# Gated relational message passing with layer norm and a dense eight-expert mixture

A Trainium2 kernel in raw Bass, and a series of changes to it. Each change is traced through the code, then its result is given.

The first block builds tables, normalises parameters and computes for each superblock of 512 edges a base node and a window offset `base_i` into `agg`; `flag` is raised if an edge falls outside its 64-node window or the offset range. If it is raised `general` runs, otherwise `fast` does, and the check's edges keep inside the windows. In the fast loop the GpSimd queue gathers rows, the vector engine multiplies them and builds one-hots, the tensor engine sums them into `PA` and turns the sums into `PT`, and `sb_add` adds them to a 64-column window of `agg`. Once per group of 256 nodes the scalar engine copies the front of `agg` to `aT`, shifts `agg` left by `T` and drains the `Z` banks, while the tensor engine runs the dense layers and experts. Semaphores such as `added`, `tr_done`, `z_full` and `z_free` order the engines.

## The inputs

The reference program's inputs, by name, type and shape:

~~~text
x: float32 [6250, 256]
src: int32 [100000]
dst: int32 [100000]
edge_type_500: int32 [100000]
L0_gnn_relation_emb: float32 [500, 256]
L0_gnn_msg_w: float32 [4, 64, 64]
L0_gnn_msg_b: float32 [4, 64]
L0_gnn_upd_w: float32 [4, 64, 64]
L0_gnn_upd_b: float32 [4, 64]
L0_gnn_gate_w: float32 [1, 256]
L0_gnn_gate_b: float32 [1]
L0_ffn_Wr: float32 [256, 8]
L0_ffn_br: float32 [8]
L0_ffn_W1: float32 [8, 256, 256]
L0_ffn_b1: float32 [8, 256]
L0_ffn_g1: float32 [8, 256]
L0_ffn_be1: float32 [8, 256]
L0_ffn_m1: float32 [8, 256]
L0_ffn_v1: float32 [8, 256]
L0_ffn_W2: float32 [8, 256, 256]
L0_ffn_b2: float32 [8, 256]
L0_ffn_g2: float32 [8, 256]
L0_ffn_be2: float32 [8, 256]
L0_ffn_m2: float32 [8, 256]
L0_ffn_v2: float32 [8, 256]
L0_ffn_Wo: float32 [8, 256, 256]
L0_ffn_bo: float32 [8, 256]
~~~

## The kernel

This version passes the check below. Parts that the changes do not touch are left out, as marked.

~~~python
from contextlib import ExitStack
import numpy as np
import concourse.bass as bass
from concourse import mybir
P = 128
D = 256
DX = 260
NE = 8
W = 64
SB = 4
GT = 2
GS = 8
LEAD = 4
LN_EPS = 1e-5
BN_EPS = 1e-3
NEG = ((0, 3), (1, 2), (2, 3))
def sizes(n, e):
    nt = -(-n // P)
    ng = -(-nt // GT)
    nsb = GS * (ng - 2) + GS + LEAD
    assert nt == GT * (ng - 1) + 1 and 0 <= nsb * SB * P - e, (nt, ng, nsb, e)
    return nt, ng, nsb
def build(nc, a, out, n, e, nrel):
    fp32, f32r, i32, bf16 = mybir.dt.float32, mybir.dt.float32r, mybir.dt.int32, mybir.dt.bfloat16
    ALU, ACT, AX = mybir.AluOpType, mybir.ActivationFunctionType, mybir.AxisListType
    NT, NG, NSB = sizes(n, e)
    NB = NSB * SB
    NBI = NB + GS * SB
    NP = NT * P
    RT = nrel // 4
    T = GT * P
    AW = 3 * T
    NW = T // W
    HB = max(h for h in range(1, 17) if NB % (2 * h) == 0)
    ds = bass.ds
    htab = nc.dram_tensor("h_table", [NP, DX], fp32, kind="Internal").ap()
    rtab = nc.dram_tensor("r_table", [nrel + 1, DX], fp32, kind="Internal").ap()
    ctx = ExitStack()
    with ctx:
        def sb(name, shape, dt=fp32):
            return ctx.enter_context(nc.sbuf_tensor(name, shape, dt))
        def sem(name):
            return ctx.enter_context(nc.semaphore(name))
# ... lines 44 to 47 left out
        def sb0(name, shape, dt=fp32):
            return early.enter_context(nc.sbuf_tensor(name, shape, dt))
        w1, w2, wo = (sb(x, [P, NE, 2, D]) for x in ("w1", "w2", "wo"))
        H = sb("H", [P, 4, SB * DX])
        R = sb("R", [P, 2, SB * DX])
# ... lines 53 to 57 left out
        S = sb("S", [P, 2, SB, W], f32r)
# ... lines 59 to 67 left out
        UT = sb("UT", [P, 2, D])
# ... lines 69 to 128 left out
        def bank(name):
            return ctx.enter_context(nc.psum_tensor(name, [P, 512], fp32))
        Z = [bank(f"z{i}") for i in range(4)]
        Y = [bank("y0"), bank("y1")]
        PA = bank("pa")
        PT = bank("pt")
# ... lines 135 to 149 left out
        HIT = NB // (2 * HB)
        assert HIT * 2 * HB == NB
        XC = 7
        NC = NT // XC if NT % XC == 0 else 1
        XN = NT // NC
        with nc.Block() as block:
# ... lines 156 to 191 left out
            def _(pool):
                pool.iota(iota_f, pattern=[[1, P]], base=0, channel_multiplier=0,
                          allow_small_or_imprecise_dtypes=True).then_inc(iotas, 1)
                pool.iota(iota_cb, pattern=[[1, P], [0, HB]], base=0, channel_multiplier=0,
                          allow_small_or_imprecise_dtypes=True).then_inc(iotas, 1)
                pool.memset(ident[:, :], 0.0).then_inc(pool_own, 1)
                pool.wait_ge(pool_own, 1)
                pool.affine_select(out=ident[:, :], in_=ident[:, :], compare_op=ALU.not_equal, fill=1.0,
                                   base=0, pattern=[[-1, P]], channel_multiplier=1).then_inc(consts, 1)
                pool.memset(xall[:, :, D:DX], 0.0).then_inc(pool_own, 1)
                pool.wait_ge(pool_own, 2)
# ... lines 203 to 208 left out
                def link(ins):
                    own[0] += 1
                    ins.then_inc(act_own, 1)
                    act.wait_ge(act_own, own[0])
# ... lines 213 to 227 left out
                act.wait_ge(ds_in, 1)
                nc.scalar.activation(dsr, dsr, ACT.Sqrt).then_inc(ds_sd, 1)
                act.wait_ge(bn_in, 1)
                nc.scalar.activation(bns[:, :, 0, :], bns[:, :, 0, :], ACT.Sqrt).then_inc(bn_sd, 1)
            @block.tensor
            def _(pe):
                pe.wait_ge(oh_lo_done, 1)
                with pe.Fori(0, HIT) as i:
                    for h in range(2):
                        pe.wait_ge(oh_lo_done, i * 2 + h + 2)
                        for b in range(HB):
                            last = pe.matmul(Y[0][:, 0:NT], oh_lo[h][:, :, b], oh_hi[h][:, :, b],
                                             start=False, stop=True, skip_group_check=True)
                        last.then_inc(oh_used, 1)
                pe.wait_ge(base_row, 1)
                pe.matmul(PA[:, 0:NSB], ones0, dloc[0:1, 0:NB:SB],
                          start=True, stop=True).then_inc(base_mm, 1)
                pe.wait_ge(cl_ready, 1)
                for m in range(2):
                    for k in range(2):
                        pe.matmul(Z[1][:, m * D:(m + 1) * D], km[:, k, m * P:(m + 1) * P], UT[:, k, :],
                                  start=k == 0, stop=k == 1)
                for k in range(2):
                    last = pe.matmul(Y[1][0:1, 0:D], mb[:, k:k + 1], UT[:, k, :], start=k == 0, stop=k == 1)
                last.then_inc(w2_mm, 1)
            @block.vector
            def _(dve):
                own = [0]
                def link(ins):
                    own[0] += 1
                    ins.then_inc(z_dve, 1)
                    dve.wait_ge(z_dve, own[0])
                v = nc.vector
                dve.wait_ge(ld_rel, 48)
                for k in range(4):
                    link(v.tensor_tensor(rprod[0:RT, :], rel[0:RT, k, :], gwb[0:RT, :], ALU.mult))
                    link(v.reduce_sum(gate[0:RT, k:k + 1], rprod[0:RT, :], AX.X))
                v.tensor_scalar(gate[0:RT, :], gate[0:RT, :], gbc[0:RT, :], None, ALU.add).then_inc(gsum, 1)
                dve.wait_ge(ld_idx, 16)
                dve.wait_ge(iotas, 2)
                v.memset(ones0, 1.0)
                v.tensor_copy(iota_w[:, :], iota_f[:, 0:W])
                v.memset(zrow, 0.0).then_inc(z_row, 1)
                v.tensor_scalar(lo_i, src[:, 0:NB], P - 1, None, ALU.bitwise_and)
                link(v.tensor_scalar(hi_i, src[:, 0:NB], 7, None, ALU.logical_shift_right))
                v.tensor_copy(lo_b, lo_i)
                v.tensor_copy(hi_b, hi_i).then_inc(bins, 1)
# ... lines 275 to 290 left out
                dve.wait_ge(ld_bn, 16)
                v.tensor_scalar(bns[:, :, 0, :], bn[:, :, 4, :], BN_EPS, None, ALU.add).then_inc(bn_in, 1)
                dve.wait_ge(ds_sd, 1)
                link(v.reciprocal(dsr, dsr))
# ... lines 295 to 305 left out
                dve.wait_ge(gexp, 1)
                link(v.tensor_scalar(egate[0:RT, :], egate[0:RT, :], 1.0, None, ALU.add))
                link(v.reciprocal(gate[0:RT, :], egate[0:RT, :]))
                link(v.memset(rext[0:RT, :, D:DX], 0.0))
# ... lines 310 to 316 left out
                link(v.tensor_tensor(bns[:, :, 0, :], bns[:, :, 0, :], bn[:, :, 1, :], ALU.mult))
                link(v.tensor_tensor(bns[:, :, 1, :], bn[:, :, 0, :], bn[:, :, 3, :], ALU.subtract))
                link(v.tensor_tensor(bns[:, :, 1, :], bns[:, :, 1, :], bns[:, :, 0, :], ALU.mult))
                link(v.tensor_tensor(bns[:, :, 1, :], bns[:, :, 1, :], bn[:, :, 2, :], ALU.add))
                dve.wait_ge(ld_cl, 64)
                for b, q in NEG:
                    kb = km[(b % 2) * 64:(b % 2) * 64 + 64, b // 2, q * 64:q * 64 + 64]
                    v.tensor_scalar(kb, kb, -1.0, None, ALU.mult)
                    us = UT[(q % 2) * 64:(q % 2) * 64 + 64, q // 2, b:D:4]
                    last = v.tensor_scalar(us, us, -1.0, None, ALU.mult)
                last.then_inc(cl_ready, 1)
                dve.wait_ge(ld_dst, 16)
                v.memset(dloc[:, NB:NB + SB], 0.0)
                v.tensor_copy(dloc[:, 0:NB], dst_i).then_inc(base_row, 1)
                dve.wait_ge(base_row, 1)
                tmp = hflat[:, 0:NB]
                viol = hflat[:, NB:2 * NB]
                link(v.memset(tmp, 0.0))
                for g in range(NG - 2):
                    lo = (GS * (g + 1) + LEAD - 1) * SB
                    hi = (GS * (g + 2) + LEAD - 1) * SB if g < NG - 3 else NB
                    link(v.memset(tmp[:, lo:hi], float(T * (g + 1))))
                link(v.tensor_tensor(viol, tmp, dloc[:, 0:NB], ALU.subtract))
                link(v.tensor_scalar(col, viol[0:1, 0:NB:SB], -1.0, 0.0, ALU.mult, ALU.max))
                v.tensor_scalar(base_i, col, float(AW - W), None, ALU.min)
                link(v.tensor_scalar(tmp, viol, -1.0, float(W - AW), ALU.mult, ALU.add))
                link(v.tensor_tensor(viol, viol, tmp, ALU.max))
                dve.wait_ge(base_mm, 1)
                link(v.tensor_tensor(dloc[:, 0:NB].rearrange("p (s b) -> p s b", b=SB),
                                     dloc[:, 0:NB].rearrange("p (s b) -> p s b", b=SB),
                                     PA[:, 0:NSB].unsqueeze(2).to_broadcast([P, NSB, SB]), ALU.subtract))
                link(v.tensor_scalar(tmp, dloc[:, 0:NB], -1.0, None, ALU.mult))
                link(v.tensor_tensor(viol, viol, tmp, ALU.max))
                link(v.tensor_scalar(tmp, dloc[:, 0:NB], float(1 - W), None, ALU.add))
                link(v.tensor_tensor(viol, viol, tmp, ALU.max))
                v.reduce_max(flag[:, 0:1], viol, AX.X).then_inc(flag_in, 1)
                dve.wait_ge(flag_all, 1)
                v.tensor_copy(flag_i[:, :], flag[0:1, 1:2])
                dve.wait_ge(w2_mm, 1)
                v.tensor_copy(W2T[:, :, :], Z[1][:, :].rearrange("p (k d) -> p k d", k=2))
                link(v.memset(umb[:, :], 0.0))
                v.tensor_copy(umb[0:1, :], Y[1][0:1, 0:D])
                v.tensor_copy(sel[:, :], ident[0:2, 1:2])
                dve.wait_ge(tab_h, 16 * NC)
                v.memset(agg[:, :, :], 0.0)
                v.tensor_copy(idx[:, 0, 0, :], src[:, (GS + LEAD + 0 * GS // 2) * SB:(GS + LEAD + 1 * GS // 2) * SB])
                v.tensor_copy(idx[:, 1, 0, :], src[:, (GS + LEAD + 1 * GS // 2) * SB:(GS + LEAD + 2 * GS // 2) * SB])
                dve.wait_ge(ld_typ, 16)
                v.tensor_copy(idx[:, 0, 1, :], typ[:, (GS + LEAD + 0 * GS // 2) * SB:(GS + LEAD + 1 * GS // 2) * SB])
                link(v.tensor_copy(idx[:, 1, 1, :], typ[:, (GS + LEAD + 1 * GS // 2) * SB:(GS + LEAD + 2 * GS // 2) * SB]))
        early.close()
        Xh = sb("Xh", [P, 2, SB * DX], f32r)
# ... lines 369 to 372 left out
        gath = [sem(f"gathered{i}") for i in range(4)]
        prod, s_ready, mm_done, p_evac, tr_done, added, idx_ok, idx_put = (sem(x) for x in
            ("products", "onehots", "window_sums", "sums_copied", "sums_turned", "sums_added", "idx_used", "idx_put"))
        x_loaded, xg_free, z_full, z_free, y_full, y_free, hg_ready, at_ready = (sem(x) for x in
            ("x_loaded", "xg_free", "z_full", "z_free", "y_full", "y_free", "hg_ready", "at_ready"))
        dd_in, dd_sd, var_in, var_sd, sm_in, sm_exp, wg_ready, wT_ready, out_ready, out_stored = (sem(x) for x in
            ("dd_in", "dd_sd", "var_in", "var_sd", "sm_in", "sm_exp", "wg_ready", "wT_ready", "out_ready", "out_stored"))
# ... lines 380 to 383 left out
        ZF = 4 + 4 * NE
        YF = 1 + GT + 1 + GT // 2 * (NE + 2)
        POS = ["A", "B1", "s0", "s2", "s3", "s5", "s6", "s8"]
        assert len(POS) == GS
        HG = GS // 2
        def jn(J, d):
            return J + d
        def wait(eng, s, J, v):
            if isinstance(v, int) and v <= 0:
                return
            eng.wait_ge(s, v)
        def fill_no(J, j, d=0):
            if isinstance(J, int):
                return 128 * ((J + d) // 4 + 1)
            return (J - j) * 32 + 128 * ((j + d) // 4 + 1)
        def sb_pool(pool, J, j, cols):
            wait(pool, lo_done, J, J - 3)
            wait(pool, prod, J, J - 1)
            pool.sem_inc(issued, 1)
            for b in range(SB):
                for tab, dst_, ix in ((rtab, R[:, j % 2, b * DX:(b + 1) * DX], cols(1, b)),
                                      (htab, H[:, j % 4, b * DX:(b + 1) * DX], cols(0, b))):
                    pool.indirect_dma_start(out=dst_, out_offset=None, in_=tab,
                                            in_offset=bass.IndirectOffsetOnAxis(ap=ix, axis=0)).then_inc(gath[j % 4], 16)
        def sb_product(dve, J, j):
            dve.wait_ge(gath[j % 4], fill_no(J, j))
            nc.vector.tensor_tensor(H[:, j % 4, :], H[:, j % 4, :], R[:, j % 2, :], ALU.mult).then_inc(prod, 1)
            wait(dve, mm_done, J, J - 1)
            nc.vector.tensor_tensor(
                S[:, j % 2, :, :], dloc[:, ds(J * SB, SB)].unsqueeze(2).to_broadcast([P, SB, W]),
                iota_w[:, :].unsqueeze(1).to_broadcast([P, SB, W]), ALU.is_equal).then_inc(s_ready, 1)
        def split_hi(act, J, j):
            act.wait_ge(prod, J + 1)
            wait(act, mm_done, J, J - 1)
            nc.scalar.activation(Xh[:, j % 2, :], H[:, j % 4, :], ACT.Copy).then_inc(hi_done, 1)
        def split_lo(dve, J, j):
            dve.wait_ge(hi_done, J + 1)
            nc.vector.tensor_tensor(Xl[:, j % 2, :], H[:, j % 4, :], Xh[:, j % 2, :].bitcast(fp32), ALU.subtract).then_inc(lo_done, 1)
        def sb_add(dve, J, j):
            if isinstance(J, int) and J < 0:
                return
            at = dve.value_load(base_i[0:1, ds(J, 1)], min_val=0, max_val=AW - W)
            wait(dve, added, J, J)
            dve.wait_ge(tr_done, J + 1)
            w_ = aggT[:, :, ds(at, W)]
            nc.vector.tensor_tensor(w_, w_, PT[:, 0:2 * W].rearrange("p (k w) -> p k w", k=2), ALU.add)
            c_ = aggC[:, ds(at, W)]
            nc.vector.tensor_tensor(c_, c_, PT[0:2, 2 * W:3 * W], ALU.add).then_inc(added, 1)
        def sb_dve(dve, J, j):
            sb_product(dve, J + 1, j + 1)
            sb_add(dve, J - 1, j - 1)
            split_lo(dve, J + 1, j + 1)
        def sb_turn(pe, J, j):
            if isinstance(J, int) and J < 0:
                return
            pe.wait_ge(p_evac, J + 1)
            wait(pe, added, J, J)
            pe.sem_inc(turning, 1)
            for k, (lo, hi) in enumerate(((0, P), (P, D), (D, D + 2))):
                last = pe.transpose(PT[0:hi - lo, k * W:(k + 1) * W], Psb[:, j % 2, lo:hi], ident[0:W, 0:W])
            last.then_inc(tr_done, 1)
        def sb_pe(pe, J, j):
            sb_turn(pe, J - 1, j - 1)
            pe.wait_ge(s_ready, J + 1)
            wait(pe, p_evac, J, J)
            pe.wait_ge(lo_done, J + 1)
            for b in range(SB):
                for x in (Xh, Xl):
                    last = pe.matmul(PA[0:W, 0:D + 2], S[:, j % 2, b, :], x[:, j % 2, b * DX:b * DX + D + 2],
                                     start=b == 0 and x is Xh, stop=b == SB - 1 and x is Xl)
            last.then_inc(mm_done, 1)
        def sb_act(act, J, j):
            split_hi(act, J + 1, j + 1)
            act.wait_ge(mm_done, J + 1)
            wait(act, tr_done, J, J - 1)
            nc.scalar.activation(Psb[:, j % 2, 0:D + 2], PA[0:W, 0:D + 2], ACT.Copy).then_inc(p_evac, 1)
        def none(pos):
            pass
        def grp_sp(sp, g, nt, nxt):
            if nxt:
                sp.wait_ge(xg_free, g + 1)
                load_x(sp, g + 1, nxt)
            sp.wait_ge(out_ready, g + 1)
            if isinstance(g, int) and nt < GT:
                rows = n - g * T
                sp.dma_start(out[g * T:n, :], acc[0:rows, 0, :]).then_inc(out_stored, 16)
            else:
                sp.dma_start(out[ds(g * T, T), :].rearrange("(t p) d -> p t d", p=P), acc[:, :, :]).then_inc(out_stored, 16)
        def load_x(sp, g, nt):
            sp.dma_start(xg[:, 0:nt, :], a["x"][ds(g * T, nt * P), :].rearrange("(t p) d -> p t d", p=P)).then_inc(x_loaded, 16)
        class Fill:
            def __init__(self, g, per, banks, first=0):
                assert per % banks == 0
                self.base, self.n, self.banks = g * per, first, banks
            def take(self):
                self.n += 1
                return (self.n - 1) % self.banks, self.base + self.n
        def turn(pe, z, nt, ready):
            pe.wait_ge(hg_ready, ready)
            for k in range(2):
                i, no = z.take()
                pe.wait_ge(z_free, no)
                for t in range(nt):
                    last = pe.transpose(Z[i][:, t * P:(t + 1) * P], hg[:, t, k * P:(k + 1) * P], ident[:, :])
                last.then_inc(z_full, 1)
            return no
        def grp_pe(pe, g, nt, hook, nxt):
            z, y = Fill(g, ZF, 4, 2), Fill(g, YF, 2)
            N = nt * P
            pe.wait_ge(at_ready, g + 1)
            i, no = y.take()
            pe.wait_ge(y_free, no)
            for t in range(nt):
                last = pe.matmul(Y[i][:, t:t + 1], aC[:, t * P:(t + 1) * P], sel[:, :], start=True, stop=True)
            last.then_inc(y_full, 1)
            hook("A")
            pe.wait_ge(z_free, z.base + 2 + 4)
            for t in range(nt):
                i, no = y.take()
                pe.wait_ge(y_free, no)
                c = slice(t * P, (t + 1) * P)
                pe.matmul(Y[i][:, 0:D], hT[:, 0, c], UT[:, 0, :], start=True, stop=False)
                pe.matmul(Y[i][:, 0:D], hT[:, 1, c], UT[:, 1, :], start=False, stop=True)
                pe.matmul(Y[i][:, D:2 * D], aT[:, 0, c], W2T[:, 0, :], start=True, stop=False)
                pe.matmul(Y[i][:, D:2 * D], aT[:, 1, c], W2T[:, 1, :], start=False, stop=False)
                pe.matmul(Y[i][:, D:2 * D], aC[:, c], umb[:, :], start=False, stop=True).then_inc(y_full, 1)
            hook("B1")
            zno = turn(pe, z, nt, g * 2 + 2)
            pe.wait_ge(z_free, zno + 4)
            i, no = y.take()
            pe.wait_ge(y_free, no)
            for t in range(nt):
                c = slice(t * P, (t + 1) * P)
                o = Y[i][:, t * NE:(t + 1) * NE]
                pe.matmul(o, hT[:, 0, c], wr[:, 0, :], start=True, stop=False)
                last = pe.matmul(o, hT[:, 1, c], wr[:, 1, :], start=False, stop=True)
            last.then_inc(y_full, 1)
            done1, done2 = {}, {}
            def layer(wt, x, e_, done, need):
                for m in range(2):
                    i, no = z.take()
                    pe.wait_ge(z_free, no)
                    if need is not None and m == 0:
                        pe.wait_ge(z_free, need + 4)
                    for k in range(2):
                        last = pe.matmul(Z[i][:, 0:N], wt[:, e_, k, m * P:(m + 1) * P], x[:, k, 0:N], start=k == 0, stop=k == 1)
                    last.then_inc(z_full, 1)
                    done[e_] = no
            for s in range(NE + 2):
# ... lines 533 to 546 left out
                if s > 1:
                    e_ = s - 2
                    pe.wait_ge(z_free, done2[e_] + 4)
                    for hf in range((nt + 1) // 2):
                        i, no = y.take()
# ... lines 552 to 566 left out
        def grp_act(act, g, nt, hook, agg_wait, nxt, col0=0, shift=False):
            z = Fill(g, ZF, 4, 2)
            N = nt * P
            s_ = nc.scalar
            def drain(dst_, f, wide=N):
                i, no = z.take()
                act.wait_ge(z_full, no)
                f(dst_, Z[i][:, 0:wide]).then_inc(z_free, 1)
            def copy(o, i_):
                return s_.activation(o, i_, ACT.Copy)
            act.wait_ge(*agg_wait)
            copy(aT[:, :, 0:N], aggT[:, :, col0:col0 + N])
            copy(aC[:, 0:N], aggC[:, col0:col0 + N]).then_inc(at_ready, 1)
            if shift:
                act.wait_ge(at_ready, g + 1)
                copy(agg[:, :, 0:T], agg[:, :, T:2 * T]).then_inc(shifted, 1)
                act.wait_ge(shifted, g * 3 + 1)
                copy(agg[:, :, T:2 * T], agg[:, :, 2 * T:3 * T]).then_inc(shifted, 1)
                act.wait_ge(shifted, g * 3 + 2)
                copy(agg[:, :, 2 * T:3 * T], zeros[:, :, :]).then_inc(shifted, 1)
            act.wait_ge(dd_in, g + 1)
            s_.activation(dd[:, 0:nt], dd[:, 0:nt], ACT.Sqrt).then_inc(dd_sd, 1)
            hook("A")
            act.wait_ge(var_in, g + 1)
            s_.activation(rs[:, 0:nt], rs[:, 0:nt], ACT.Sqrt).then_inc(var_sd, 1)
            for k in range(2):
                drain(hT[:, k, 0:N], copy)
            hook("B1")
            act.wait_ge(sm_in, g + 1)
            s_.activation(wg[:, 0:nt, :], wg[:, 0:nt, :], ACT.Exp).then_inc(sm_exp, 1)
            def layer(l, e_, o):
                for m in range(2):
                    c = e_ * 2 + m
                    drain(o[:, m, 0:N], lambda d_, i_: s_.activation(
                        d_, i_, ACT.Relu, bias=bns[:, l, 1, c:c + 1], scale=bns[:, l, 0, c:c + 1]))
            for s in range(NE + 2):
                if s < NE:
                    layer(0, s, h1[:, s % 2, :, :])
                if 0 < s <= NE:
                    layer(1, s - 1, h2[:, (s - 1) % 2, :, :])
                if s == NE and nxt:
                    N = nxt * P
                    for k in range(2):
                        drain(hT[:, k, 0:N], copy, N)
                hook(f"s{s}")
        def norm_x(dve, g, nt, link):
            v = nc.vector
            v.tensor_copy(gm[:, 0, 0:nt], mean[:, ds(g * GT, nt)])
            link(v.tensor_copy(gm[:, 1, 0:nt], rstd[:, ds(g * GT, nt)]))
            dve.wait_ge(x_loaded, g * 16 + 16)
            for t in range(nt):
                last = v.tensor_scalar(hg[:, t, :], xg[:, t, :], gm[:, 0, t:t + 1], gm[:, 1, t:t + 1], ALU.add, ALU.mult)
            last.then_inc(hg_ready, 1)
            dve.wait_ge(hg_ready, g * 2 + 1)
            link(v.tensor_tensor(xg[:, 0:nt, :], xg[:, 0:nt, :], ub_all[:, :].unsqueeze(1).to_broadcast([P, nt, D]), ALU.add))
        def grp_dve(dve, g, nt, hook, own, g0, per, nxt, shift=False):
            y = Fill(g, YF, 2)
            v = nc.vector
            count = [0]
            base = (g - g0) * per
            def mark(ins):
                count[0] += 1
                ins.then_inc(own, 1)
                return count[0]
            def since(c):
                dve.wait_ge(own, base + c)
            def link(ins):
                since(mark(ins))
            def full():
                i, no = y.take()
                dve.wait_ge(y_full, no)
                return Y[i]
# ... lines 639 to 649 left out
            for t in range(nt):
                b = full()
                link(v.scalar_tensor_tensor(out=acc[:, t, :], in0=b[:, D:2 * D], scalar=dd[:, t:t + 1], in1=xg[:, t, :],
                                            op0=ALU.mult, op1=ALU.add))
                v.tensor_tensor(acc[:, t, :], acc[:, t, :], b[:, 0:D], ALU.add).then_inc(y_free, 1)
            v.sem_inc(xg_free, 1)
            dve.wait_ge(y_free, y.base + y.n + 2)
            for t in range(nt):
                m_ = mark(v.bn_stats(st[:, t, :], acc[:, t, :]))
# ... lines 659 to 662 left out
            since(m_)
            v.tensor_scalar(rs[:, 0:nt], mv[:, 0:nt, 1:2].rearrange("p t o -> p (t o)"), LN_EPS, None, ALU.add).then_inc(var_in, 1)
            dve.wait_ge(var_sd, g + 1)
            link(v.reciprocal(rs[:, 0:nt], rs[:, 0:nt]))
# ... lines 667 to 686 left out
            for s in range(NE + 2):
                if s == 2:
                    for hf in range((nt + 1) // 2):
# ... lines 690 to 692 left out
                        last.then_inc(y_free, 1)
                    dve.wait_ge(y_free, y.base + y.n + 2)
                    dve.sem_inc(wT_ready, 1)
                if s > 1:
# ... lines 697 to 711 left out
            for hf in range((nt + 1) // 2):
                b = full()
                w_ = min(nt - 2 * hf, 2) * D
                o = acc[:, 2 * hf:min(nt, 2 * hf + 2), :].rearrange("p t d -> p (t d)")
                v.tensor_tensor(o, o, b[:, 0:w_], ALU.add).then_inc(y_free, 1)
            dve.wait_ge(y_free, y.base + y.n + 2)
            dve.sem_inc(out_ready, 1)
            assert not nxt or count[0] == per, count[0]
        PER = 1 + GT + 2 * GT + 1 + 5 + 2 + GT // 2 * NE
        SCAN = NSB * NW
        def each_group(eng, scan, emit):
            with eng.Fori(0, NG - 2) as g:
                scan(g)
                emit(g, GT, 0, GT)
            for i in range(2):
                scan(NG - 2 + i)
                emit(NG - 2 + i, (GT, 1)[i], 1, (1, 0)[i])
        def branches(eng, fast, general):
            broken = eng.value_load(flag_i[0:1, 0:1], min_val=-NP, max_val=NP)
            with eng.If(broken > 0):
                general()
            with eng.Else():
                fast()
        with nc.Block() as block:
            @block.sync
            def _(sp):
                load_x(sp, 0, GT)
                sp.sem_inc(out_stored, 16)
                with sp.Fori(0, NG - 2) as g:
                    grp_sp(sp, g, GT, GT)
                grp_sp(sp, NG - 2, GT, 1)
                grp_sp(sp, NG - 1, 1, 0)
                sp.wait_ge(out_stored, 16 * NG + 16)
            @block.gpsimd
            def _(pool):
                def fast():
                    for J in range(GS + LEAD):
                        sb_pool(pool, J, J, lambda s, b: (src, typ)[s][:, J * SB + b:J * SB + b + 1])
                    with pool.Fori(1, NG - 1) as k:
                        for j in range(GS):
                            if j % HG == 0:
                                if j == 0:
                                    pool.wait_ge(idx_put, k * 2 - 1)
                                else:
                                    pool.wait_ge(idx_put, k * 2)
                            sb_pool(pool, k * GS + (LEAD + j), j, lambda s, b: idx[:, j // HG, s, (j % HG) * SB + b:(j % HG) * SB + b + 1])
                    sb_pool(pool, NSB, NSB, lambda s, b: (src, typ)[s][:, NSB * SB + b:NSB * SB + b + 1])
                def general():
                    def scan(g):
                        with pool.Fori(0, NSB) as J:
                            pool.wait_ge(g_idx, g * NSB + J + 1)
                            pool.sem_inc(issued, 1)
                            for b in range(SB):
                                for tab, dst_, s in ((rtab, R, 1), (htab, H, 0)):
                                    pool.indirect_dma_start(
                                        out=dst_[:, 0, b * DX:(b + 1) * DX], out_offset=None, in_=tab,
                                        in_offset=bass.IndirectOffsetOnAxis(ap=idx[:, 0, s, b:b + 1], axis=0)).then_inc(g_gath, 16)
                    each_group(pool, scan, lambda g, nt, i, nxt: None)
                branches(pool, fast, general)
            @block.scalar
            def _(act):
                def fast():
                    split_hi(act, 0, 0)
                    for J in range(GS + LEAD):
                        sb_act(act, J, J)
                    with act.Fori(1, NG - 1) as k:
                        hook = lambda p: p in POS and sb_act(act, k * GS + (LEAD + POS.index(p)), POS.index(p))
                        grp_act(act, k - 1, GT, hook, (added, k * GS + (LEAD - 1)), GT, 0, True)
                    grp_act(act, NG - 2, GT, none, (added, NSB), 1)
                    grp_act(act, NG - 1, 1, none, (added, NSB), 0, T)
                def general():
                    def scan(g):
                        with act.Fori(0, NSB) as J:
                            act.wait_ge(prod, g * NSB + J + 1)
                            nc.scalar.activation(Xh[:, 0, :], H[:, 0, :], ACT.Copy).then_inc(hi_done, 1)
                            with act.Fori(0, NW) as w:
                                act.wait_ge(g_mm, g * SCAN + J * NW + w + 1)
                                nc.scalar.activation(Psb[:, 0, 0:D + 2], PA[0:W, 0:D + 2], ACT.Copy).then_inc(g_ev, 1)
                    each_group(act, scan, lambda g, nt, i, nxt: grp_act(act, g, nt, none, (g_add, g * SCAN + SCAN), nxt))
                z = Fill(0, ZF, 4)
                for k in range(2):
                    i, no = z.take()
                    act.wait_ge(z_full, no)
                    nc.scalar.activation(hT[:, k, :], Z[i][:, 0:T], ACT.Copy).then_inc(z_free, 1)
                branches(act, fast, general)
            @block.tensor
            def _(pe):
                def fast():
                    for J in range(GS + LEAD):
                        sb_pe(pe, J, J)
                    with pe.Fori(1, NG - 1) as k:
                        hook = lambda p: p in POS and sb_pe(pe, k * GS + (LEAD + POS.index(p)), POS.index(p))
                        grp_pe(pe, k - 1, GT, hook, GT)
                    sb_turn(pe, NSB - 1, NSB - 1)
                    grp_pe(pe, NG - 2, GT, none, 1)
                    grp_pe(pe, NG - 1, 1, none, 0)
                def general():
                    def scan(g):
                        with pe.Fori(0, NSB) as J:
                            with pe.Fori(0, NW) as w:
                                at = g * SCAN + J * NW + w + 1
                                pe.wait_ge(g_s, at)
                                for b in range(SB):
                                    for x in (Xh, Xl):
                                        last = pe.matmul(PA[0:W, 0:D + 2], S[:, 0, b, :], x[:, 0, b * DX:b * DX + D + 2],
                                                         start=b == 0 and x is Xh, stop=b == SB - 1 and x is Xl)
                                last.then_inc(g_mm, 1)
                                pe.wait_ge(g_ev, at)
                                pe.sem_inc(turning, 1)
                                for k, (lo, hi) in enumerate(((0, P), (P, D), (D, D + 2))):
                                    last = pe.transpose(PT[0:hi - lo, k * W:(k + 1) * W], Psb[:, 0, lo:hi], ident[0:W, 0:W])
                                last.then_inc(g_tr, 1)
                    each_group(pe, scan, lambda g, nt, i, nxt: grp_pe(pe, g, nt, none, nxt))
# ... lines 825 to 827 left out
            def _(dve):
                v = nc.vector
                dve.sem_inc(z_free, 4)
                dve.sem_inc(y_free, 2)
                first = [0]
                def link(ins):
                    first[0] += 1
                    ins.then_inc(f_own[3], 1)
                    dve.wait_ge(f_own[3], first[0])
                link(v.memset(zeros[:, :, :], 0.0))
                norm_x(dve, 0, GT, link)
                def fast():
                    dve.sem_inc(idx_put, 2)
                    sb_product(dve, 0, 0)
                    split_lo(dve, 0, 0)
                    for J in range(GS + LEAD):
                        sb_dve(dve, J, J)
                    with dve.Fori(1, NG - 1) as k:
                        def hook(p):
                            if p not in POS:
                                return
                            j = POS.index(p)
                            J = k * GS + (LEAD + j)
                            sb_dve(dve, J, j)
                            if j % HG == HG - 1:
                                hf = j // HG
                                for s, t in enumerate((src, typ)):
                                    last = v.tensor_copy(idx[:, hf, s, :], t[:, ds((k * GS + (LEAD + GS + HG * hf)) * SB, HG * SB)])
                                last.then_inc(idx_put, 1)
                        grp_dve(dve, k - 1, GT, hook, f_own[0], 0, PER, GT, True)
                    sb_add(dve, NSB - 1, NSB - 1)
                    grp_dve(dve, NG - 2, GT, none, f_own[1], NG - 2, PER, 1)
                    grp_dve(dve, NG - 1, 1, none, f_own[1], NG - 2, PER, 0)
                def general():
                    dl = dloc[:, 0:NB].rearrange("p (s b) -> p s b", b=SB)
                    link(v.tensor_tensor(dl, dl, PA[:, 0:NSB].unsqueeze(2).to_broadcast([P, NSB, SB]), ALU.add))
                    def scan(g):
                        with dve.Fori(0, NSB) as J:
                            for s, t in enumerate((src, typ)):
                                last = v.tensor_copy(idx[:, 0, s, 0:SB], t[:, ds(J * SB, SB)])
                            last.then_inc(g_idx, 1)
                            dve.wait_ge(g_gath, (g * NSB + J) * 128 + 128)
                            v.tensor_tensor(H[:, 0, :], H[:, 0, :], R[:, 0, :], ALU.mult).then_inc(prod, 1)
                            dve.wait_ge(hi_done, g * NSB + J + 1)
                            v.tensor_tensor(Xl[:, 0, :], H[:, 0, :], Xh[:, 0, :].bitcast(fp32), ALU.subtract)
                            v.tensor_copy(dwin[:, :], dloc[:, ds(J * SB, SB)]).then_inc(g_own, 1)
                            with dve.Fori(0, NW) as w:
                                at = g * SCAN + J * NW + w + 1
                                dve.wait_ge(g_own, g * (NSB * (NW + 1) + 2) + J * (NW + 1) + w + 1)
                                v.tensor_tensor(S[:, 0, :, :], dwin[:, :].unsqueeze(2).to_broadcast([P, SB, W]),
                                                iota_w[:, :].unsqueeze(1).to_broadcast([P, SB, W]), ALU.is_equal).then_inc(g_s, 1)
                                dve.wait_ge(g_s, at)
                                v.tensor_scalar(dwin[:, :], dwin[:, :], float(-W), None, ALU.add).then_inc(g_own, 1)
                                dve.wait_ge(g_tr, at)
                                w_ = aggT[:, :, ds(w * W, W)]
                                v.tensor_tensor(w_, w_, PT[:, 0:2 * W].rearrange("p (k w) -> p k w", k=2), ALU.add)
                                c_ = aggC[:, ds(w * W, W)]
                                v.tensor_tensor(c_, c_, PT[0:2, 2 * W:3 * W], ALU.add).then_inc(g_add, 1)
                                dve.wait_ge(g_add, at)
                        v.tensor_scalar(dloc[:, 0:NB], dloc[:, 0:NB], float(-T), None, ALU.add).then_inc(g_own, 1)
                        dve.wait_ge(at_ready, g + 1)
                        v.memset(agg[:, :, :], 0.0).then_inc(g_own, 1)
                        dve.wait_ge(g_own, (g + 1) * (NSB * (NW + 1) + 2))
                    each_group(dve, scan, lambda g, nt, i, nxt: grp_dve(dve, g, nt, none, f_own[i], i * (NG - 2), PER, nxt))
                branches(dve, fast, general)
def layout(x, src, dst, edge_type_500, L0_gnn_relation_emb, L0_gnn_msg_w, L0_gnn_msg_b, L0_gnn_upd_w,
# ... lines 894 to 897 left out
    def cols(v, fill, wide):
        v = np.asarray(v)
        o = np.full(wide * P, fill, v.dtype)
        o[:e] = v
        return np.ascontiguousarray(o.reshape(wide, P).T)
# ... lines 903 to 923 left out
def kernel(**inputs):
    import concourse.bacc as bacc
    from concourse.bass_utils import run_bass_kernel_spmd
    data, n, e, nrel = layout(**inputs)
    nc = bacc.Bacc("TRN2", target_bir_lowering=False, num_devices=1)
    arrays = {f"in_{k}": np.ascontiguousarray(v) for k, v in data.items()}
    aps = {k[3:]: nc.dram_tensor(k, v.shape, mybir.dt.from_np(v.dtype), kind="ExternalInput").ap() for k, v in arrays.items()}
    out = nc.dram_tensor("out", (n, D), mybir.dt.float32, kind="ExternalOutput").ap()
    build(nc, aps, out, n, e, nrel)
    r = run_bass_kernel_spmd(nc, [arrays], core_ids=[0])
    return r.results[0]["out"]
~~~

## The check

Each version is built for the chip and then run in the instruction-level simulator with its race detector on. The run must end, and the outputs must be finite and agree with the reference within bounds. A version can fail by a data race (a PSUM bank conflict among them), a semaphore race, a deadlock, NaN or inf, wrong values, a read of memory that it has not written, or a refusal by the build. The simulator fills memory that was never written with NaN and refuses most reads of bytes that still belong to an earlier tile.

## Change 1, to the kernel above

~~~diff
--- before.py
+++ after.py
@@ -776,7 +776,7 @@
                         sb_act(act, J, J)
                     with act.Fori(1, NG - 1) as k:
                         hook = lambda p: p in POS and sb_act(act, k * GS + (LEAD + POS.index(p)), POS.index(p))
-                        grp_act(act, k - 1, GT, hook, (added, k * GS + (LEAD - 1)), GT, 0, True)
+                        grp_act(act, k - 1, GT, hook, (added, k * GS + (LEAD - 2)), GT, 0, True)
                     grp_act(act, NG - 2, GT, none, (added, NSB), 1)
                     grp_act(act, NG - 1, 1, none, (added, NSB), 0, T)
                 def general():
~~~

The change lowers by one the count of `added` for which `grp_act` waits in the fast loop before it copies and shifts `agg`. Two things are to be checked: whether every `sb_add` issued before a group is complete when `grp_act` copies `aggT` and `aggC`, and whether no `sb_add` placed with the old offset can touch `agg` while the `shifted` copies run.

Ahead of the fast loop the vector engine calls `sb_dve` for `J` = 0 to 11, and each call makes `sb_add(dve, J - 1, j - 1)`. Superblocks 0 to 10 are thus added before group 0, which is 11 increments of `added`. With `k` = 1 the new wait asks for 8 + 2 = 10. Count 10 is also what the add of superblock 10 waits for in `wait(dve, added, J, J)`, so it releases that add and the scalar engine's copies alike. The scalar engine's earlier wait, `mm_done` at 12, stands behind the transposes of superblock 10 into `PT` and not behind its add.

For superblock 10 `tmp` is 0, so `base_i` places it in an unshifted `agg`. Eight superblocks to 256 nodes are 32 nodes each, which puts it at about column 320. The copy to `aT` reads columns 0 to 255. The first shift, `copy(agg[:, :, 0:T], agg[:, :, T:2 * T])`, reads columns 256 to 511, and its one further wait is on `at_ready`. The add's write to about columns 320 to 383 of `agg` is unordered against that read, a data race.

Verdict: it fails with a data race.

Result: the version failed with a data race.

~~~text
RaceCondition: Single-core race (core 0)
READ(agg) without proper synchronization with prior op WRITE(agg) which is DVE instruction #319, but this READ is only synchronized with DVE instructions through #317.
Prior Instruction I-5198 : DVE TensorTensor out=[dt.float32@agg_set:R[DVE_tmp_5201][[2304, 128], [768, 2], [1, 64]]] in=[dt.float32@agg_set:R[DVE_tmp_5201][[2304, 128], [768, 2], [1, 64]], dt.float32@pt_set:[[512, 128], [1, 128]]] op=AluOpType.add 
Current Instruction I-1968 : ACT Activation wait:S[at_ready]>=R[Activation_Activation_fast_fori_1955_i_snap_1958] out=[dt.float32@agg_set:[[2304, 128], [768, 3], [1, 256]]] in=[dt.float32@agg_set+256:[[2304, 128], [768, 3], [1, 256]], 0, 1, 0] func=ActivationFunctionType.Copy  update:S[sums_shifted]++1
~~~

## Change 2, to the kernel above

~~~diff
--- before.py
+++ after.py
@@ -333,8 +333,8 @@
                 viol = hflat[:, NB:2 * NB]
                 link(v.memset(tmp, 0.0))
                 for g in range(NG - 2):
-                    lo = (GS * (g + 1) + LEAD - 1) * SB
-                    hi = (GS * (g + 2) + LEAD - 1) * SB if g < NG - 3 else NB
+                    lo = (GS * (g + 1) + LEAD - 2) * SB
+                    hi = (GS * (g + 2) + LEAD - 2) * SB if g < NG - 3 else NB
                     link(v.memset(tmp[:, lo:hi], float(T * (g + 1))))
                 link(v.tensor_tensor(viol, tmp, dloc[:, 0:NB], ALU.subtract))
                 link(v.tensor_scalar(col, viol[0:1, 0:NB:SB], -1.0, 0.0, ALU.mult, ALU.max))
~~~

The change makes `tmp` step by `T` one superblock earlier, at `LEAD - 2`, and leaves the order of `sb_add` and the `added` wait unchanged. Two things are to be checked: whether `base_i` for superblock `GS * (g + 1) + LEAD - 2` matches the shifts of `agg` made before its `sb_add`, and whether `flag` sends to `general` any input whose windows the fast path would misplace.

`sb_dve` still makes `sb_add(dve, J - 1, j - 1)`, so the calls for `J` = 0 to 11 add superblocks 0 to 10 before group 0. `grp_act` waits for `added` at `k * GS + (LEAD - 1)`, 11 for `k` = 1, before its first shift. Superblock 10 is therefore added while column 0 of `agg` is still node 0. The new `lo` for `g` = 0 is `(8 + 4 - 2) * SB`, the first block of superblock 10, so `tmp` there is now 256. `base_i` becomes the node less 256, and the sums land 256 columns too far left, among columns that `copy(aT[:, :, 0:N], aggT[:, :, col0:col0 + N])` hands to an earlier group. Superblock 8k + 2 meets this on every trip.

`viol` compares `dloc` with that same `tmp` and never with the shifts already made. It is raised only by a node below `tmp`, more than 704 above it, or outside the 64-node window. At 32 nodes a superblock, superblock 10 starts at node 320, offset 64, which raises nothing. `fast` runs with misplaced windows and gives wrong values.

Verdict: it gives wrong values.

Result: the version gave wrong values.

~~~text
output 0 (6250, 256): relative error 3.335e-02 (under 2e-2 is asked for); farthest at (871, 165): 1.0216656923294067 for 0.38794177770614624
~~~

## Change 3, to the kernel above

~~~diff
--- before.py
+++ after.py
@@ -488,16 +488,17 @@
                 last.then_inc(z_full, 1)
             return no
         def grp_pe(pe, g, nt, hook, nxt):
-            z, y = Fill(g, ZF, 4, 2), Fill(g, YF, 2)
+            z, y = Fill(g, ZF, 3, 2), Fill(g, YF, 2)
             N = nt * P
+            hook("A")
             pe.wait_ge(at_ready, g + 1)
             i, no = y.take()
             pe.wait_ge(y_free, no)
             for t in range(nt):
                 last = pe.matmul(Y[i][:, t:t + 1], aC[:, t * P:(t + 1) * P], sel[:, :], start=True, stop=True)
             last.then_inc(y_full, 1)
-            hook("A")
-            pe.wait_ge(z_free, z.base + 2 + 4)
+            hook("B0")
+            pe.wait_ge(z_free, z.base + 2 + 3)
             for t in range(nt):
                 i, no = y.take()
                 pe.wait_ge(y_free, no)
@@ -509,7 +510,7 @@
                 pe.matmul(Y[i][:, D:2 * D], aC[:, c], umb[:, :], start=False, stop=True).then_inc(y_full, 1)
             hook("B1")
             zno = turn(pe, z, nt, g * 2 + 2)
-            pe.wait_ge(z_free, zno + 4)
+            pe.wait_ge(z_free, zno + 3)
             i, no = y.take()
             pe.wait_ge(y_free, no)
             for t in range(nt):
~~~

In `grp_pe` the `Z` rotation goes from four banks to three, two `z_free` waits drop by one, `hook("A")` moves ahead of the `at_ready` wait, and `hook("B0")` is added. Two things are to be checked: whether `grp_pe` and `grp_act` name the same `Z` bank for each fill, and whether the new `z_free` counts, given the initial four, still mean that `hT` is fully drained.

`grp_act` keeps `Fill(g, ZF, 4, 2)`, while `grp_pe` now has `Fill(g, ZF, 3, 2)`; `ZF` is 36, so the divisibility assert holds for both. In group 0 fill 3 is bank (3 - 1) % 3 = 2 on the tensor engine and (3 - 1) % 4 = 2 on the scalar engine. Fill 4 is bank 0 for the writer and bank 3 for the reader. `turn` raises `z_full` to 4 after writing `Z[0]`, and `drain(hT[:, k, 0:N], copy)` with `k` = 1 then reads `Z[3]`. The setup matmuls wrote `Z[1]`, the opening drains name banks 0 and 1, and a count modulo 3 never reaches 3. `Z[3]` is read uninitialised.

`z_free` starts at 4, so fill `no` is drained at `no + 4`. After `turn`, `zno` is 4 and `zno + 3` = 7 covers no fill past 3, leaving `hT[:, 1]` unguarded, a second fault. The read of `Z[3]` needs fill 3 drained and `z_full` at 4; the router matmuls need those two events as well and take `hT[:, 0]` first, so `Z[3]` is met first.

Verdict: it reads memory that it has not written, or goes out of bounds.

Result: the version read memory that it had not written, or went out of bounds.

~~~text
RuntimeError: Attempt to read data for psum tensor z3 (id: 4) accessed memory that's uninitialized
~~~
